# A change to a kernel

A Trainium2 kernel in raw Bass. Each change is traced through the code before it is run; then its result is given, and at the end why.

## The inputs

From the reference program:

~~~python
kernel_name = 'mk_xattn_seq_d1_seqx_r8_1af5b7'
_drawn_inputs = setup_inputs
def setup_inputs(seed: int=0):
    np.random.seed(seed)
    _w = jnp.asarray
    def _rec_inputs():
        import jax
        import jax.numpy as jnp
        _rk = jax.random.key(seed)
        x = -0.0002928 + 1 * jax.random.normal(jax.random.fold_in(_rk, 1), (16, 100, 128), jnp.float32)
        _lenS = 100 - jax.random.randint(jax.random.fold_in(_rk, 7), (16,), 0, max(1, 100 // 4) + 1, jnp.int32)
        _lenS2 = 1444 - jax.random.randint(jax.random.fold_in(_rk, 8), (16,), 0, max(1, 1444 // 4) + 1, jnp.int32)
        _ctx_1024P = jax.random.normal(jax.random.fold_in(_rk, 11), (16, 16, 128), jnp.float32)
        _ctx_1024c = jax.random.dirichlet(jax.random.fold_in(_rk, 511), 0.3 * jnp.ones((16,), jnp.float32), (16, 1444))
        _ctx_1024t = jnp.einsum('bsk,bkd->bsd', _ctx_1024c, _ctx_1024P)
        _ctx_1024t = _ctx_1024t * jax.lax.rsqrt(jnp.mean(jnp.square(_ctx_1024t)) + 1e-12) * 0.953939
        ctx_1024 = -1.39393e-06 + 0.999914 * (_ctx_1024t + 0.3 * jax.random.normal(jax.random.fold_in(_rk, 611), (16, 1444, 128), jnp.float32))
        return (x, ctx_1024)
    x, ctx_1024 = _rec_inputs()
    def _L0_xattn_setup():
        import jax, jax.numpy as jnp
        import numpy as np
        NUM_HEADS = 16
        NEG = jnp.float32(-2 ** 32 + 1)
        key = jax.random.key(seed)
        ks = jax.random.split(key, 6)
        B, S, D = (2, 256, 128)
        init = (2.0 / (D + D)) ** 0.5
        return {'queries': jax.random.normal(ks[0], (B, S, D), jnp.float32), 'keys': jax.random.normal(ks[1], (B, S, D), jnp.float32), 'values': jax.random.normal(ks[2], (B, S, D), jnp.float32), 'Wq': jax.random.normal(ks[3], (D, D), jnp.float32) * init, 'bq': jnp.zeros((D,), jnp.float32), 'Wk': jax.random.normal(ks[4], (D, D), jnp.float32) * init, 'bk': jnp.zeros((D,), jnp.float32), 'Wv': jax.random.normal(ks[5], (D, D), jnp.float32) * init, 'bv': jnp.zeros((D,), jnp.float32)}
    _L0_xattn_all = _L0_xattn_setup()
    _L0_xattn_in = {k: v for k, v in _L0_xattn_all.items() if k in ('Wq', 'bq', 'Wk', 'bk', 'Wv', 'bv')}
    del _L0_xattn_all
    return {'x': x, 'ctx_1024': ctx_1024, 'L0_xattn_Wq': _L0_xattn_in['Wq'], 'L0_xattn_bq': _L0_xattn_in['bq'], 'L0_xattn_Wk': _L0_xattn_in['Wk'], 'L0_xattn_bk': _L0_xattn_in['bk'], 'L0_xattn_Wv': _L0_xattn_in['Wv'], 'L0_xattn_bv': _L0_xattn_in['bv']}
def setup_inputs(seed=0):
    import zlib
    import numpy as np
    out = dict(_drawn_inputs(seed))
    spreads = {'L0_xattn_bq': (0.0, 0.8), 'L0_xattn_bk': (0.0, 2.0), 'L0_xattn_bv': (0.0, 0.1)}
    factors = {}
    for name, (base, spread) in spreads.items():
        noise = np.random.default_rng([zlib.crc32(name.encode()), seed]).standard_normal(out[name].shape)
        drawn = base * np.exp(spread * noise) if base else spread * noise
        out[name] = jnp.asarray(drawn.astype(out[name].dtype))
    for name, factor in factors.items():
        out[name] = (out[name] * factor).astype(out[name].dtype)
    return out
~~~

## The kernel

This version passes the check below. Parts that the changes do not touch are left out, as marked.

~~~python
from contextlib import ExitStack
import concourse.bass as bass
from concourse import mybir
F32 = mybir.dt.float32
F32R = mybir.dt.float32r
I32 = mybir.dt.int32
ALU = mybir.AluOpType
ACT = mybir.ActivationFunctionType
AX = mybir.AxisListType
P = 128
BANK = 512
SLOTS = 4
HEADS = 16
QUAD = 4
PAIR = 2
VCOLS = 32
TILE = 64
SCORE_SLOTS = 3
# ... lines 19 to 36 left out
):
    B, SQ, D = x.shape
    SK = ctxT.shape[2]
    DH = D // HEADS
    SCALE = 1.0 / DH ** 0.5
    KT = -(-SK // P)
    SKP = KT * P
    QUADS = HEADS // QUAD
    PAIRS = HEADS // PAIR
    HALVES = 2
    HALF_PAIRS = PAIRS // HALVES
    HALF_QUADS = QUADS // HALVES
# ... lines 49 to 51 left out
    TCOLS = TILE_HEADS * SQ
    QCOLS = QUAD * SQ
    PCOLS = PAIR * SQ
    VW = D + 1
    VGROUP = 3
    VGROUPS = KT // VGROUP
    KCHUNKS = SKP // BANK
    KPARTS = 4
    KCOLS = SK // KPARTS
    assert KPARTS * KCOLS == SK and KCHUNKS <= KPARTS
    QB = 4
    QGROUPS = B // QB
# ... lines 64 to 67 left out
    SPANS = 4
    SPAN = SQ // SPANS
# ... lines 70 to 75 left out
    V_BANKS = (0, 1, 2, 3)
    Q_SPREAD_BANK = 4
# ... lines 78 to 82 left out
    with ctx:
        def sb(name, shape, dt=F32):
            return ctx.enter_context(nc.sbuf_tensor(name, shape, dt))
        def sem(name):
            return ctx.enter_context(nc.semaphore(name))
        wq_sb = sb("wq_sb", [P, D])
        wk_sb = sb("wk_sb", [P, D])
        wq_mixed = sb("wq_mixed", [P, D])
        wk_mixed = sb("wk_mixed", [P, D])
        wv_sb = sb("wv_sb", [P, VW])
        bq_sb = sb("bq_sb", [P, 1])
        bk_sb = sb("bk_sb", [P, 1])
# ... lines 95 to 101 left out
        queryT = sb("queryT", [P, B * SQ])
        query_rep = sb("query_rep", [P, QUADS, B * SQ], F32R)
        query_bd = sb("query_bd", [P, 2, QUADS, TCOLS], F32R)
        k_raw = sb("k_raw", [P, SKP])
        k_cent = sb("k_cent", [P, SKP])
        k_high = sb("k_high", [P, SK], F32R)
# ... lines 108 to 114 stand in the diff
        probs = sb("probs", [P, PROB_SLOTS, HALF_QUADS, QCOLS])
        turned = sb("turned", [P, HALVES, PAIR, SPANS, VCOLS])
        inv_den = sb("inv_den", [P, HALVES, PAIR, SPANS])
# ... lines 118 to 125 stand in the diff
        ones = sb("ones", [P, P])
        bound_terms = sb("bound_terms", [P, B])
# ... lines 128 to 132 left out
        g_values = values[:, 0].rearrange("p a b c -> p (a b c)")[:, 0:KT * D].rearrange("p (n w) -> p n w", w=D)
        g_mask = probs[:].rearrange("p a b c -> p (a b c)")[:, 0:SKP]
        g_scores = probs[:].rearrange("p a b c -> p (a b c)")[0:SQ, SKP:2 * SKP]
        g_probsT = values[:, 1].rearrange("p a b c -> p (a b c)")[:, 0:KT * P].rearrange("p (n q) -> p n q", q=P)
# ... lines 137 to 145 stand in the diff
        work_ps = psum[:, SCORE_SLOTS * HALF_QUADS + 1, :]
        o_spans = o_ps.rearrange("p (h j g r) -> p h j g r", h=HALVES, j=PAIR, g=SPANS)
        first_xT_loaded = sem("first_xT_loaded")
        xT_loaded = sem("xT_loaded")
        wq_loaded = sem("wq_loaded")
        bq_loaded = sem("bq_loaded")
# ... lines 152 to 158 stand in the diff
        ones_ready = sem("ones_ready")
        table_loaded = sem("table_loaded")
        wq_permuted = sem("wq_permuted")
        wk_permuted = sem("wk_permuted")
        values_zeroed = sem("values_zeroed")
        ident_ready = sem("ident_ready")
# ... lines 165 to 171 stand in the diff
        first_q_selected = sem("first_q_selected")
        first_q_spread = sem("first_q_spread")
# ... lines 174 to 183 stand in the diff
        work_filled = sem("work_filled")
        work_free = sem("work_free")
        k_max_ready = sem("k_max_ready")
        first_k_low = sem("first_k_low")
        k_high_ready = sem("k_high_ready")
        k_cent_ready = sem("k_cent_ready")
        k_low_ready = sem("k_low_ready")
        k_replicated = sem("k_replicated")
# ... lines 192 to 204 left out
        bound_made = sem("bound_made")
        kept_counted = sem("kept_counted")
        selectors_zeroed = sem("selectors_zeroed")
        selectors_ready = sem("selectors_ready")
# ... lines 209 to 214 stand in the diff
        g_prepared = sem("g_prepared")
        g_keys_made = sem("g_keys_made")
# ... lines 217 to 222 left out
        g_copied = sem("g_copied")
        g_summed = sem("g_summed")
# ... lines 225 to 231 stand in the diff
                return 0
            skipped = KPARTS if isinstance(b, int) and b == B - 1 else 0
            return FIRST_WORKS + WORKS * (b - 1) - skipped
        def pairs_loop(eng, first, last, body):
# ... lines 236 to 238 left out
        def general_path(eng, body, after=lambda: None):
            eng.wait_ge(path_chosen, 1)
            passed = eng.value_load(bounded[0:1, 0:1], min_val=0, max_val=B)
            with eng.If(passed < B):
                with nc.Fori(0, B, engines=[eng.engine]) as b:
                    body(b)
# ... lines 245 to 252 stand in the diff
            def load_keys(b, parity):
                sp.dma_start(keyT[:, parity, 0:SK], row(ctxT, b)).then_inc(key_loaded[parity], 16)
            def replicate(parity, source, slots):
                for s in slots:
                    sp.dma_start(k_parts[s:P:SLOTS, parity, :, 0:SK].bitcast(F32),
                                 source[:].bitcast(F32)).then_inc(k_replicated, 16)
            def spread_keys(b, parity):
                sp.wait_ge(k_high_ready, b + 1)
                replicate(parity, k_high, (0, 2))
                sp.wait_ge(k_low_ready, 2 * b + 1)
# ... lines 263 to 265 left out
            def load_residual(b, parity):
                for c in range(HALF_PAIRS):
                    at = c * VCOLS
                    sp.dma_start(residual[at:at + SPAN, parity], by_spans(x, b, c)
                                 ).then_inc(residual_loaded[parity], 16)
            def store(b, parity):
                sp.wait_ge(out_ready, b + 1)
# ... lines 273 to 286 stand in the diff
                sp.dma_start(keyT[:, 0, c * BANK:end], ctxT[0][:, c * BANK:end]
                             ).then_inc(first_keys_loaded[c], 16)
# ... lines 289 to 313 stand in the diff
                    sp.wait_ge(work_filled, works_before(b) + VGROUPS)
                    load_keys(b + 3, 1 - parity)
                sp.wait_ge(out_stored, 16 * HALF_PAIRS * b)
                load_residual(b + 1, 1 - parity)
                if spread:
                    sp.wait_ge(scores_ready, UNITS * (b + 1))
                    spread_keys(b + 2, parity)
            pairs_loop(sp, 1, B - 3, batch)
            batch(B - 3, (B - 3) % 2, load=False)
            batch(B - 2, (B - 2) % 2, load=False, spread=False)
            store(B - 2, B % 2)
# ... lines 325 to 330 stand in the diff
            general_path(sp, general, lambda: sp.wait_ge(g_stored, 16 * B))
        @block.gpsimd
        def _(pool):
            nc.gpsimd.memset(quad_base[:], 1.0).then_inc(base_step, 1)
            pool.wait_ge(base_step, 1)
            nc.gpsimd.affine_select(out=quad_base[:], in_=quad_base[:], compare_op=ALU.is_equal, fill=0.0, base=0,
                                    pattern=[[-1, QUADS], [-QUADS, 32]], channel_multiplier=1).then_inc(base_step, 1)
# ... lines 338 to 343 left out
            nc.gpsimd.memset(keyT[:, :, SK:SKP], 0.0).then_inc(pads_zeroed, 1)
            nc.gpsimd.memset(wv_sb[:, D:VW], 1.0).then_inc(pads_zeroed, 1)
            nc.gpsimd.memset(ident[:], 0.0).then_inc(ident_ready, 1)
            pool.wait_ge(ident_ready, 1)
            nc.gpsimd.affine_select(out=ident[:], in_=ident[:], compare_op=ALU.not_equal, fill=1.0, base=0,
                                    pattern=[[-1, P]], channel_multiplier=1).then_inc(ident_ready, 1)
# ... lines 350 to 374 stand in the diff
            nc.scalar.activation(unused[:], ones[:, 0:1], ACT.Exp).then_inc(table_loaded, 1)
            act.wait_ge(bq_loaded, 16)
# ... lines 377 to 385 left out
            def spread_first(c, quads):
                end = min((c + 1) * BANK, SK)
                for t in quads:
                    act.wait_ge(first_k_selected, c * QUADS + t + 1)
# ... lines 390 to 414 left out
        def _(pe):
            def work(index):
                if not isinstance(index, int) or index > 0:
                    pe.wait_ge(work_free, index)
            def project_keys(bank, parity, at, to):
                for m in range(0, P, VCOLS):
                    mm = nc.tensor.matmul(bank[m:m + VCOLS, 0:to - at], wk_mixed[:, m:m + VCOLS],
                                          keyT[:, parity, at:to], start=True, stop=True)
                return mm
            def project_values(bank, parity, g, n):
                at = (g * VGROUP + n) * P
                for m in range(0, P, VCOLS):
                    mm = nc.tensor.matmul(bank[m:m + VCOLS, n * VW:(n + 1) * VW],
                                          keyT[:, parity, at + m:at + m + VCOLS], wv_sb[:], start=True, stop=True)
                return mm
            def prepare(b, parity, k, index):
                if k == 0:
                    pe.wait_ge(key_loaded[parity], 8 * (b - parity) + 16 * parity)
                work(index)
                if k < KPARTS:
                    mm = project_keys(work_ps, parity, k * KCOLS, (k + 1) * KCOLS)
                else:
# ... lines 437 to 442 stand in the diff
                    if u == 0:
                        pe.wait_ge(first_k_spread, QUADS)
                        pe.wait_ge(first_q_spread, TILE_HEADS)
                elif u == 0:
                    pe.wait_ge(k_replicated, 16 * SLOTS * b)
# ... lines 448 to 450 left out
                for n in range(HALF_QUADS):
                    t = half * HALF_QUADS + n
                    for j in range(TILES):
                        rows = slice(j * TILE, (j + 1) * TILE)
                        mm = nc.tensor.matmul(scores_ps[:, u % SCORE_SLOTS, j, n * TCOLS:(n + 1) * TCOLS],
                                              k_parts[rows, parity, t, kt * P:(kt + 1) * P],
                                              query_bd[rows, parity, t, :], start=True, stop=True)
                mm.then_inc(scores_ready, 1)
            def value_products(b, parity, u):
# ... lines 460 to 465 left out
                for c in range(HALF_PAIRS):
                    n, tile = divmod(c, TILES)
                    mm = nc.tensor.matmul(
                        o_spans[c * VCOLS:(c + 1) * VCOLS, half, :, :, 0:SPAN],
                        values[:, parity, kt, half * HALF_PAIRS + c, :],
                        probs[:, u % PROB_SLOTS, tile, n * PCOLS:(n + 1) * PCOLS].rearrange(
                            "p (j g r) -> p j g r", j=PAIR, r=SPAN),
# ... lines 473 to 483 stand in the diff
                used = works_before(b)
                side = FIRST_SIDE_WORK if first else LAST_SIDE_WORK if last else SIDE_WORK
                def next_scores(u):
                    if u < UNITS:
                        scores(b, parity, u)
                    elif not last:
                        scores(b + 1, 1 - parity, u - UNITS)
# ... lines 491 to 508 stand in the diff
                    if last and cycle == CYCLES // 2 + 1:
# ... lines 510 to 512 left out
                return used
# ... lines 514 to 520 stand in the diff
                                 start=True, stop=True).then_inc(checks_summed, 1)
            def count_batches():
                pe.wait_ge(check_step, 4)
                nc.tensor.matmul(work_ps[0:1, 0:1], batch_checks[:, 3:4], ones[0:B, 0:1],
                                 start=True, stop=True).then_inc(checks_summed, 1)
            def project_queries(g):
                nc.tensor.matmul(psum[:, Q_BANKS[g], 0:QB * SQ], wq_mixed[:], xT_sb[:, g * QB * SQ:(g + 1) * QB * SQ],
                                 start=True, stop=True).then_inc(q_projected, 1)
            def first_scores(u):
                if u < EARLY_UNITS:
                    pe.wait_ge(first_evacuated, KCHUNKS + (u + 1) * HALF_QUADS)
                scores(0, 0, u)
            def select(bank, t, high, low, high_kind, low_kind):
                nc.tensor.matmul(bank, selectors[:, t, high_kind], high, start=True, stop=False)
                return nc.tensor.matmul(bank, selectors[:, t, low_kind], low, start=False, stop=True)
# ... lines 536 to 538 left out
            pe.wait_ge(wq_permuted, 1)
            pe.wait_ge(first_xT_loaded, 16)
            project_queries(0)
            pe.wait_ge(wk_permuted, 1)
            for c in range(KCHUNKS):
                pe.wait_ge(first_keys_loaded[c], 16)
                project_keys(psum[:, K_BANKS[c], :], 0, c * BANK, min((c + 1) * BANK, SK)).then_inc(first_projected, 1)
# ... lines 546 to 552 stand in the diff
            for g in range(1, QGROUPS):
                project_queries(g)
            def first_values(g):
                if g > 0:
                    pe.wait_ge(first_evacuated, g)
                for n in range(VGROUP):
                    mm = project_values(psum[:, V_BANKS[g], :], 0, g, n)
                mm.then_inc(first_projected, 1)
# ... lines 561 to 595 left out
            used = batch(B - 1, 1, last=True)
            def general(b):
# ... lines 598 to 608 left out
                with nc.Fori(0, HEADS, engines=[pe.engine]) as h:
# ... lines 610 to 612 left out
                    for c in range(KCHUNKS):
                        mm = nc.tensor.matmul(psum[0:SQ, c, :], g_query, g_keys[:, c * BANK:(c + 1) * BANK],
# ... lines 615 to 617 left out
                    for kt in range(KT):
                        c, m = divmod(kt, BANK // P)
                        mm = nc.tensor.transpose(psum[:, KCHUNKS + c, m * P:m * P + SQ],
# ... lines 621 to 623 left out
                    for kt in range(KT):
                        mm = nc.tensor.matmul(work_ps[0:SQ, 0:DH], g_probsT[:, kt, 0:SQ],
                                              g_values[:, kt, bass.ds(h * DH, DH)],
                                              start=(kt == 0), stop=(kt == KT - 1))
                    mm.then_inc(g_summed, 1)
            general_path(pe, general)
        @block.vector
        def _(dve):
            v = nc.vector
            def read_keys(b, c, index, before=True):
                step = KCOLS if before else BANK
                at, to = c * step, min((c + 1) * step, SK)
                filled, free, bank = (work_filled, work_free, work_ps) if before else \
                    (first_projected, first_evacuated, psum[:, K_BANKS[c], :])
                if c == 0 and before:
                    dve.wait_ge(k_high_ready, b)
                    dve.wait_ge(k_cent_ready, b)
# ... lines 641 to 664 stand in the diff
                dve.wait_ge(filled, index + 1)
                work = bank[:, 0:VGROUP * VW].rearrange("p (n w) -> p n w", w=VW)
                v.tensor_scalar(keep[:, g * VGROUP:(g + 1) * VGROUP], work[:, :, D], 0.0, None, ALU.not_equal
                                ).then_inc(keep_ready, 1)
                v.tensor_tensor(v_biased[:, g], work[:, :, 0:D],
                                bv_sb[:].unsqueeze(1).to_broadcast([P, VGROUP, D]), ALU.add
                                ).then_inc(free, 1)
            def mask_values(b, parity, g, index, before=True):
                dve.wait_ge(keep_ready, VGROUPS * b + g + 1)
                dve.wait_ge(work_free if before else first_evacuated, index + 1)
                for n in range(VGROUP):
                    kt = g * VGROUP + n
                    v.tensor_scalar(values[:, parity, kt, :, 0:PAIR * DH],
                                    v_biased[:, g, n].rearrange("p (a w) -> p a w", w=PAIR * DH),
                                    0.0, keep[:, kt:kt + 1], ALU.max, ALU.mult).then_inc(v_ready, 1)
            def finish_values(b, parity, g, index):
                read_values(b, g, index)
                mask_values(b, parity, g, index)
            def finish_keep(b, parity):
                v.tensor_copy(values[:, parity, :, :, PAIR * DH],
                              keep[:].unsqueeze(2).to_broadcast([P, KT, PAIRS])).then_inc(v_ready, 1)
                at = slice(b, b + 1) if isinstance(b, int) else bass.ds(b, 1)
# ... lines 687 to 696 left out
            def turn_outputs(b):
                dve.wait_ge(pv_done, UNITS * (b + 1))
                v.transpose(turned[:].rearrange("p h j g w -> p (h j g w)"), o_ps).then_inc(o_copied, 1)
            def finish_outputs(b, parity):
                at = slice(b, b + 1) if isinstance(b, int) else bass.ds(b, 1)
                dve.wait_ge(o_copied, b + 1)
                v.tensor_scalar(inv_den[:], turned[:, :, :, :, PAIR * DH], DEN_FLOOR, None, ALU.max).then_inc(den_read, 1)
# ... lines 704 to 707 left out
                v.tensor_tensor(i, i, row_mask[:, :, at].rearrange("p g a -> p (g a)").unsqueeze(1).to_broadcast(
                    [P, HALVES * PAIR, SPANS]), ALU.mult).then_inc(den_masked, 1)
                dve.wait_ge(den_masked, b + 1)
                for j in range(PAIR):
                    v.tensor_tensor(o_norm[:, :, :, j * DH:(j + 1) * DH], turned[:, :, j, :, j * DH:(j + 1) * DH],
                                    inv_den[:, :, j].unsqueeze(3).to_broadcast([P, HALVES, SPANS, DH]),
                                    ALU.mult).then_inc(o_half_normed, 1)
# ... lines 715 to 730 stand in the diff
                    dve.wait_ge(k_cent_ready, b + 1)
                    low_keys(k_low_ready, slice(0, SK // 2))
# ... lines 733 to 765 stand in the diff
                    finish_outputs(b - 1, 1 - parity)
                    return
                for g in range(VGROUPS):
                    finish_values(b + 1, 1 - parity, g, used + g)
                    if g < 2:
                        finish_keys(b + 1, g)
                    elif g == 2:
# ... lines 773 to 805 stand in the diff
                                selectors[:, :, Q_HIGH, :, 0].bitcast(F32).rearrange("p t (j d) -> p t j d", d=DH),
                                AX.X, ALU.add).then_inc(selectors_ready, 1)
            def mix_columns(target, source, done):
                v.tensor_copy(target[:].rearrange("d (i t) -> d i t", t=QUADS),
                              source[:].rearrange("d (t i) -> d i t", t=QUADS)).then_inc(done, 1)
            v.memset(ones[:], 1.0).then_inc(ones_ready, 1)
# ... lines 812 to 833 stand in the diff
            dve.wait_ge(k_cent_ready, 1)
            dve.wait_ge(wv_loaded, 32)
            low_keys(first_k_low, slice(0, BANK))
            read_values(0, 0, KCHUNKS, False)
            read_values(0, 1, KCHUNKS + 1, False)
            low_keys(first_k_low, slice(BANK, 2 * BANK))
            read_values(0, 2, KCHUNKS + 2, False)
            read_values(0, 3, KCHUNKS + 3, False)
            low_keys(k_low_ready, slice(2 * BANK, SK))
            dve.wait_ge(values_zeroed, 1)
# ... lines 844 to 854 stand in the diff
            batch(B - 2, (B - 2) % 2, keys=False)
            batch(B - 1, 1, last=True)
            dve.wait_ge(checks_summed, 1)
            v.tensor_reduce(batch_checks[:, 0:1], work_ps[0:B, 0:HEADS], AX.X, ALU.max).then_inc(check_step, 1)
# ... lines 859 to 867 left out
            v.tensor_copy(bounded[:], work_ps[0:1, 0:1]).then_inc(path_chosen, 1)
# ... lines 869 to 872 left out
            def general(b):
                at = bass.ds(b, 1)
# ... lines 875 to 890 left out
                with nc.Fori(0, HEADS, engines=[dve.engine]) as h:
# ... lines 892 to 900 left out
                    v.tensor_tensor(g_scores, g_scores, g_mask[0:SQ], ALU.add).then_inc(g_masked, 1)
                    dve.wait_ge(g_masked, 4 * n + 2)
                    v.tensor_reduce(g_stat[:, 0:1], g_scores[:, 0:SK], AX.X, ALU.max).then_inc(g_masked, 1)
                    dve.wait_ge(g_masked, 4 * n + 3)
                    v.memset(g_scores[:, SK:SKP], 0.0)
                    v.tensor_scalar(g_stat[:, 1:2], g_stat[:, 0:1], -1.0, None, ALU.mult).then_inc(g_masked, 1)
# ... lines 907 to 909 left out
                    for c in range(KCHUNKS):
                        m = BANK // P
                        ins = v.tensor_copy(g_probsT[:, c * m:(c + 1) * m, 0:SQ],
                                            psum[:, KCHUNKS + c, :].rearrange("p (n q) -> p n q", q=P)[:, :, 0:SQ])
                    ins.then_inc(g_copied, 1)
                    dve.wait_ge(g_summed, n + 1)
                    dve.wait_ge(g_inverted, n + 1)
# ... lines 917 to 924 stand in the diff
def kernel(**inputs):
# ... lines 926 to 947 left out
~~~

## The check

Each version is built for the chip and then run in the instruction-level simulator with its race detector on. The run must end, and the outputs must be finite and agree with the reference within bounds. A version can fail by a data race, a semaphore race, a deadlock, NaN or inf, wrong values, a read of memory that it has not written, or a refusal by the build. The simulator fills memory that was never written with NaN and refuses most reads of bytes that still belong to an earlier tile.

## Change 1, to the kernel above

~~~diff
--- before.py
+++ after.py
@@ -108,7 +108,9 @@
         k_low = sb("k_low", [P, SK], F32R)
         k_parts = sb("k_parts", [P, 2, QUADS, SKP], F32R)
         k_chunk_max = sb("k_chunk_max", [P, KPARTS])
-        k_max = sb("k_max", [P, 2])
+        k_max = sb("k_max", [P, B])
+        late_high = sb("late_high", [P, QGROUPS - 1, QB * SQ], F32R)
+        late_low = sb("late_low", [P, QGROUPS - 1, QB * SQ], F32R)
         v_biased = sb("v_biased", [P, VGROUPS, VGROUP, D])
         keep = sb("keep", [P, KT])
         values = sb("values", [P, 2, KT, PAIRS, VCOLS])
@@ -118,8 +120,7 @@
         o_norm = sb("o_norm", [P, HALVES, SPANS, PAIR * DH])
         residual = sb("residual", [P, 2, HALVES, SPANS, PAIR * DH])
         row_mask = sb("row_mask", [P, SPANS, B])
-        x_sb = sb("x_sb", [SQ, B, D])
-        q_sum = sb("q_sum", [SQ, B])
+        row_pick = turned[0:SQ].rearrange("q h j g w -> q (h j) (g w)")
         q_mask = sb("q_mask", [SQ, B])
         q_max = sb("q_max", [P, B])
         head_sum = sb("head_sum", [P, HEADS])
@@ -137,9 +138,10 @@
         g_query = turned[:].rearrange("p h j g w -> p (h j g w)")[:, 0:SQ]
         g_out = o_norm[0:SQ].rearrange("q h g e -> q (h g e)")
         g_stat = sb("g_stat", [SQ, 4])
+        g_x = v_biased[0:SQ, 0, 0, :]
         xT_sb = values[:, 1].rearrange("p a b c -> p (a b c)")[:, 0:B * SQ]
-        q_high = k_parts[:, 1, 0:QGROUPS, 0:QB * SQ]
-        q_low = k_parts[:, 1, 0:QGROUPS, QB * SQ:2 * QB * SQ]
+        q_high = k_parts[:, 1, 0, 0:QB * SQ]
+        q_low = k_parts[:, 1, 1, 0:QB * SQ]
         psum = ctx.enter_context(nc.psum_tensor("psum", [P, SCORE_SLOTS * HALF_QUADS + 2, BANK], F32))
         scores_ps = psum[:, 0:SCORE_SLOTS * HALF_QUADS, :].rearrange("p (a b) c -> p a b c", b=HALF_QUADS)
         o_ps = psum[:, SCORE_SLOTS * HALF_QUADS, :]
@@ -152,7 +154,6 @@
         bk_loaded = sem("bk_loaded")
         wk_loaded = sem("wk_loaded")
         wv_loaded = sem("wv_loaded")
-        x_loaded = sem("x_loaded")
         first_keys_loaded = [sem(f"first_keys_loaded{c}") for c in range(KCHUNKS)]
         key_loaded = [sem("even_keys_loaded"), sem("odd_keys_loaded")]
         pads_zeroed = sem("pads_zeroed")
@@ -165,7 +166,6 @@
         mask_step = sem("mask_step")
         q_projected = sem("q_projected")
         q_relued = sem("q_relued")
-        q_high_ready = sem("q_high_ready")
         q_split = sem("q_split")
         base_step = sem("base_step")
         selectors_made = sem("selectors_made")
@@ -174,10 +174,11 @@
         first_k_selected = sem("first_k_selected")
         first_k_spread = sem("first_k_spread")
         q_replicated = sem("q_replicated")
-        q_summed = sem("q_summed")
-        q_masked = sem("q_masked")
+        rows_picked = sem("rows_picked")
+        late_high_ready = sem("late_high_ready")
+        late_split = sem("late_split")
+        late_replicated = sem("late_replicated")
         q_maxed = sem("q_maxed")
-        rows_masked = sem("rows_masked")
         residual_loaded = [sem("even_residual_loaded"), sem("odd_residual_loaded")]
         first_projected = sem("first_projected")
         first_evacuated = sem("first_evacuated")
@@ -209,6 +210,7 @@
         checks_summed = sem("checks_summed")
         check_step = sem("check_step")
         path_chosen = sem("path_chosen")
+        g_x_loaded = sem("g_x_loaded")
         g_loaded = sem("g_loaded")
         g_projected = sem("g_projected")
         g_values_projected = sem("g_values_projected")
@@ -225,7 +227,8 @@
         g_head_done = sem("g_head_done")
         g_out_made = sem("g_out_made")
         g_stored = sem("g_stored")
-        FIRST_WORKS = KPARTS + VGROUPS + KPARTS
+        SUMS = 1
+        FIRST_WORKS = SUMS + KPARTS + VGROUPS + KPARTS + 1
         WORKS = VGROUPS + KPARTS
         def works_before(b):
             if isinstance(b, int) and b == 0:
@@ -245,8 +248,6 @@
                 after()
         def row(ap, b):
             return ap[b] if isinstance(b, int) else ap[bass.ds(b, 1)].rearrange("a p n -> (a p) n")
-        def x_rows(b):
-            return x_sb[:, b, :] if isinstance(b, int) else x_sb[:, bass.ds(b, 1), :].rearrange("q a d -> q (a d)")
         block = ctx.enter_context(nc.Block())
         @block.sync
         def _(sp):
@@ -273,14 +274,6 @@
                 for c in range(HALF_PAIRS):
                     at = c * VCOLS
                     sp.dma_start(by_spans(out, b, c), residual[at:at + SPAN, parity]).then_inc(out_stored, 16)
-            def spread_masks():
-                sp.wait_ge(q_masked, 1)
-                sp.wait_ge(pads_zeroed, 4)
-                for c in range(HALF_PAIRS):
-                    for g in range(SPANS):
-                        at = c * VCOLS
-                        sp.dma_start(row_mask[at:at + SPAN, g, :], q_mask[g * SPAN:(g + 1) * SPAN, :]
-                                     ).then_inc(rows_masked, 16)
             sp.dma_start(wk_sb[:], Wk).then_inc(wk_loaded, 16)
             for c in range(KCHUNKS):
                 end = min((c + 1) * BANK, SK)
@@ -289,25 +282,29 @@
             sp.dma_start(wv_sb[:, 0:D], Wv).then_inc(wv_loaded, 16)
             sp.dma_start(bv_sb[:], bv.to_broadcast([P, D])).then_inc(wv_loaded, 16)
             load_keys(1, 1)
-            sp.dma_start(x_sb[:], x.rearrange("b q d -> q b d")).then_inc(x_loaded, 16)
-            sp.wait_ge(q_relued, 2)
-            for ready, count, source, slots in ((q_high_ready, 1, q_high, (0, 1)), (q_split, 3, q_low, (2, 3))):
+            sp.wait_ge(pads_zeroed, 4)
+            sp.wait_ge(first_evacuated, KCHUNKS)
+            load_residual(0, 0)
+            load_residual(1, 1)
+            for ready, count, source, slots in ((q_relued, 2, q_high, (0, 1)), (q_split, 2, q_low, (2, 3))):
                 sp.wait_ge(ready, count)
                 for n in slots:
-                    sp.dma_start(query_rep[n:P:SLOTS].rearrange("p t (g n) -> p t g n", n=QB * SQ).bitcast(F32),
+                    sp.dma_start(query_rep[n:P:SLOTS, :, 0:QB * SQ].bitcast(F32),
                                  source.bitcast(F32)).then_inc(q_replicated, 16)
             sp.wait_ge(first_evacuated, KCHUNKS + VGROUPS)
             load_keys(2, 0)
             sp.wait_ge(first_q_selected, 1)
             sp.wait_ge(q_replicated, 16 * SLOTS)
             spread_keys(1, 1)
-            spread_masks()
-            load_residual(0, 0)
-            load_residual(1, 1)
-            sp.wait_ge(work_filled, KPARTS + VGROUPS)
+            sp.wait_ge(work_filled, SUMS + KPARTS + VGROUPS)
             load_keys(3, 1)
             sp.wait_ge(scores_ready, UNITS)
             spread_keys(2, 0)
+            for ready, source, slots in ((late_high_ready, late_high, (0, 1)), (late_split, late_low, (2, 3))):
+                sp.wait_ge(ready, 1)
+                for n in slots:
+                    sp.dma_start(query_rep[n:P:SLOTS, :, QB * SQ:].bitcast(F32),
+                                 source[:].rearrange("p g n -> p (g n)").bitcast(F32)).then_inc(late_replicated, 16)
             def batch(b, parity, load=True, spread=True):
                 store(b - 1, 1 - parity)
                 if load:
@@ -325,6 +322,7 @@
             store(B - 1, 1 - B % 2)
             sp.wait_ge(out_stored, 16 * HALF_PAIRS * B)
             def general(b):
+                sp.dma_start(g_x, row(x, b)).then_inc(g_x_loaded, 16)
                 sp.dma_start(keyT[:, 0, 0:SK], row(ctxT, b)).then_inc(g_loaded, 16)
                 sp.wait_ge(g_out_made, b + 1)
                 sp.dma_start(row(out, b), g_out).then_inc(g_stored, 16)
@@ -350,25 +348,29 @@
             pool.wait_ge(ident_ready, 2)
             nc.gpsimd.memset(values[:, 0, :, :, PAIR * DH + 1:], 0.0).then_inc(values_zeroed, 1)
             nc.gpsimd.memset(k_parts[:, :, :, SK:SKP].bitcast(F32), 0.0).then_inc(pads_zeroed, 1)
-            nc.gpsimd.memset(residual[:], 0.0)
-            nc.gpsimd.memset(row_mask[:], 0.0).then_inc(pads_zeroed, 1)
+            nc.gpsimd.memset(residual[:], 0.0).then_inc(pads_zeroed, 1)
+            nc.gpsimd.memset(row_pick, 1.0).then_inc(rows_picked, 1)
+            pool.wait_ge(rows_picked, 1)
+            nc.gpsimd.affine_select(out=row_pick, in_=row_pick, compare_op=ALU.is_equal, fill=0.0, base=0,
+                                    pattern=[[-SPAN, SPANS], [0, HALF_PAIRS], [-1, VCOLS]], channel_multiplier=1
+                                    ).then_inc(rows_picked, 1)
             pool.wait_ge(first_evacuated, KCHUNKS + VGROUPS)
-            pool.wait_ge(q_projected, QGROUPS)
+            pool.wait_ge(work_filled, SUMS)
             nc.gpsimd.memset(values[:, 1, :, :, PAIR * DH + 1:], 0.0).then_inc(values_zeroed, 1)
         @block.scalar
         def _(act):
-            act.dma_start(wq_sb[:], Wq).then_inc(wq_loaded, 16)
+            act.dma_start(bk_sb[:], bk.rearrange("(t i) o -> i t o", t=QUADS), allow_slow_non_contiguous=True
+                          ).then_inc(bk_loaded, 16)
             act.dma_start(xT_sb[:, 0:QB * SQ].rearrange("p (b q) -> p b q", b=QB), xT[:, 0:QB, :]
                           ).then_inc(first_xT_loaded, 16)
+            act.dma_start(wq_sb[:], Wq).then_inc(wq_loaded, 16)
             act.dma_start(bq_sb[:], bq.rearrange("(t i) o -> i t o", t=QUADS), allow_slow_non_contiguous=True
                           ).then_inc(bq_loaded, 16)
-            act.dma_start(bk_sb[:], bk.rearrange("(t i) o -> i t o", t=QUADS), allow_slow_non_contiguous=True
-                          ).then_inc(bk_loaded, 16)
             act.dma_start(xT_sb[:, QB * SQ:].rearrange("p (b q) -> p b q", q=SQ), xT[:, QB:, :]
                           ).then_inc(xT_loaded, 16)
             def relu_queries(g):
                 act.wait_ge(q_projected, g + 1)
-                for target in (queryT[:, g * QB * SQ:(g + 1) * QB * SQ], q_high[:, g, :])[0:2 if g == 0 else 1]:
+                for target in (queryT[:, g * QB * SQ:(g + 1) * QB * SQ], q_high)[0:2 if g == 0 else 1]:
                     nc.scalar.activation(target, psum[:, Q_BANKS[g], 0:QB * SQ], ACT.Relu, bias=bq_sb[:]
                                          ).then_inc(q_relued, 1)
             act.wait_ge(ones_ready, 1)
@@ -437,6 +439,19 @@
                     for n in range(VGROUP):
                         mm = project_values(work_ps, parity, k - KPARTS, n)
                 mm.then_inc(work_filled, 1)
+            def sum_queries(index):
+                work(index)
+                for b in range(B):
+                    mm = nc.tensor.matmul(work_ps[0:SQ, b:b + 1], xT_sb[:, b * SQ:(b + 1) * SQ], ones[:, 0:1],
+                                          start=True, stop=True)
+                mm.then_inc(work_filled, 1)
+            def pick_rows(index):
+                work(index)
+                pe.wait_ge(rows_picked, 2)
+                for g in range(SPANS):
+                    mm = nc.tensor.matmul(work_ps[:, g * B:(g + 1) * B], row_pick[:, g, :], q_mask[:],
+                                          start=True, stop=True)
+                mm.then_inc(work_filled, 1)
             def scores(b, parity, u):
                 kt, half = divmod(u, HALVES)
                 if isinstance(b, int) and b == 0:
@@ -473,11 +488,12 @@
                         start=(u == 0), stop=(kt == KT - 1), skip_group_check=True)
                 mm.then_inc(pv_done, 1)
             NEXT, AFTER = 1, 2
+            SUM, ROWS = -1, -2
             KEYS = tuple((c, AFTER) for c in range(KPARTS))
             VALUES = tuple((KPARTS + g, NEXT) for g in range(VGROUPS))
             SIDE_WORK = tuple((step,) for step in VALUES + KEYS)
-            FIRST_SIDE_WORK = (((0, NEXT),), ((1, NEXT), (2, NEXT)), ((3, NEXT), VALUES[0]), VALUES[1:2], VALUES[2:3],
-                               (VALUES[3], KEYS[0]), KEYS[1:3], KEYS[3:4])
+            FIRST_SIDE_WORK = (((SUM, NEXT), (0, NEXT)), ((1, NEXT), (2, NEXT)), ((3, NEXT), VALUES[0]), VALUES[1:2],
+                               VALUES[2:3], (VALUES[3], KEYS[0]), KEYS[1:3], (KEYS[3], (ROWS, NEXT)))
             LAST_SIDE_WORK = ((),) * CYCLES
             assert CYCLES == len(SIDE_WORK) == len(FIRST_SIDE_WORK) == len(LAST_SIDE_WORK)
             def batch(b, parity, first=False, last=False, keys=True):
@@ -491,18 +507,25 @@
                 def side_work(step):
                     nonlocal used
                     k, ahead = step
-                    if keys or ahead == NEXT:
+                    if k == SUM:
+                        sum_queries(used)
+                        used = used + 1
+                    elif k == ROWS:
+                        pick_rows(used)
+                        used = used + 1
+                    elif keys or ahead == NEXT:
                         prepare(b + ahead, (parity + ahead) % 2, k, used)
                         used = used + 1
                 for cycle in range(CYCLES):
                     units = range(cycle * CYCLE, (cycle + 1) * CYCLE)
-                    for step in side[cycle][:-1]:
+                    early = 0 if first and cycle == 0 else max(len(side[cycle]) - 1, 0)
+                    for step in side[cycle][:early]:
                         side_work(step)
                     for u in units:
                         next_scores(u + LEAD)
                     if first and cycle == 0:
                         pe.wait_ge(first_k_spread, KCHUNKS * QUADS)
-                    for step in side[cycle][-1:]:
+                    for step in side[cycle][early:]:
                         side_work(step)
                     if last and cycle == CYCLES // 2:
                         check_batches(used)
@@ -514,7 +537,7 @@
             def check_batches(used):
                 pe.wait_ge(selectors_ready, 1)
                 work(used)
-                pe.wait_ge(bound_made, B)
+                pe.wait_ge(bound_made, 1)
                 nc.tensor.matmul(work_ps[0:B, 0:HEADS], bound_terms[:], head_sum[:], start=True, stop=True)
                 pe.wait_ge(kept_counted, B)
                 nc.tensor.matmul(work_ps[0:B, HEADS:HEADS + 1], kept_keys[:], ones[:, 0:1],
@@ -546,7 +569,7 @@
             pe.wait_ge(selectors_made, 1)
             pe.wait_ge(q_split, 1)
             for t in range(QUADS):
-                mm = select(psum[:, Q_SPREAD_BANK, t * SQ:(t + 1) * SQ], t, q_high[:, 0, 0:SQ], q_low[:, 0, 0:SQ],
+                mm = select(psum[:, Q_SPREAD_BANK, t * SQ:(t + 1) * SQ], t, q_high[:, 0:SQ], q_low[:, 0:SQ],
                             Q_HIGH, Q_LOW)
             mm.then_inc(first_q_selected, 1)
             pe.wait_ge(xT_loaded, 16)
@@ -641,24 +664,28 @@
                 dve.wait_ge(filled, index + 1)
                 v.tensor_scalar(k_raw[:, at:to], bank[:, 0:to - at], bk_sb[:], None,
                                 ALU.add, ALU.max, accum_out=k_chunk_max[:, c:c + 1]).then_inc(free, 1)
-            def max_keys(b, parity, used, before=True):
+            def of_batch(ap, b):
+                return ap[:, b:b + 1] if isinstance(b, int) else ap[:, bass.ds(b, 1)]
+            def max_keys(b, used, before=True):
                 dve.wait_ge(work_free if before else first_evacuated, used)
-                v.tensor_reduce(k_max[:, parity:parity + 1], k_chunk_max[:, 0:KPARTS if before else KCHUNKS],
+                v.tensor_reduce(of_batch(k_max, b), k_chunk_max[:, 0:KPARTS if before else KCHUNKS],
                                 AX.X, ALU.max).then_inc(k_max_ready, 1)
                 dve.wait_ge(k_max_ready, 2 * b + 1)
-                v.tensor_scalar(k_max[:, parity:parity + 1], k_max[:, parity:parity + 1], 0.0, None, ALU.max
+                v.tensor_scalar(of_batch(k_max, b), of_batch(k_max, b), 0.0, None, ALU.max
                                 ).then_inc(k_max_ready, 1)
                 dve.wait_ge(k_max_ready, 2 * b + 2)
-            def center_keys(target, parity, done):
-                v.tensor_scalar(target[:, 0:SK], k_raw[:, 0:SK], 0.0, k_max[:, parity:parity + 1], ALU.max, ALU.subtract
+            def center_keys(target, b, done):
+                v.tensor_scalar(target[:, 0:SK], k_raw[:, 0:SK], 0.0, of_batch(k_max, b), ALU.max, ALU.subtract
                                 ).then_inc(done, 1)
             def low_keys(done, at=slice(0, SK)):
                 v.tensor_tensor(k_low[:, at], k_cent[:, at], k_high[:, at].bitcast(F32), ALU.subtract
                                 ).then_inc(done, 1)
-            def bound_scores(b, parity):
-                at = slice(b, b + 1) if isinstance(b, int) else bass.ds(b, 1)
-                v.tensor_tensor(bound_terms[:, at], k_max[:, parity:parity + 1], q_max[:, at], ALU.mult
-                                ).then_inc(bound_made, 1)
+            def bound_scores():
+                v.tensor_reduce(q_max[:], queryT[:].rearrange("p (b q) -> p b q", b=B), AX.X, ALU.max
+                                ).then_inc(q_maxed, 1)
+                dve.wait_ge(q_maxed, 1)
+                dve.wait_ge(k_max_ready, 2 * B)
+                v.tensor_tensor(bound_terms[:], k_max[:], q_max[:], ALU.mult).then_inc(bound_made, 1)
             def read_values(b, g, index, before=True):
                 filled, free, bank = (work_filled, work_free, work_ps) if before else \
                     (first_projected, first_evacuated, psum[:, V_BANKS[g], :])
@@ -715,16 +742,12 @@
                 dve.wait_ge(o_half_normed, PAIR * (b + 1))
                 dve.wait_ge(residual_loaded[parity], 8 * HALF_PAIRS * (b - parity) + 16 * HALF_PAIRS)
                 v.tensor_tensor(residual[:, parity], residual[:, parity], o_norm[:], ALU.add).then_inc(out_ready, 1)
-            def split_keys(b, parity, used):
-                max_keys(b, parity, used)
-                if not isinstance(b, int) or b > 1:
-                    turn_outputs(b - 2)
-                if isinstance(b, int) and b == 1:
-                    dve.wait_ge(first_k_selected, KCHUNKS * QUADS)
-                else:
-                    dve.wait_ge(k_replicated, 16 * SLOTS * (b - 1))
-                center_keys(k_high, parity, k_high_ready)
-                center_keys(k_cent, parity, k_cent_ready)
+            def split_keys(b, used):
+                max_keys(b, used)
+                turn_outputs(b - 2)
+                dve.wait_ge(k_replicated, 16 * SLOTS * (b - 1))
+                center_keys(k_high, b, k_high_ready)
+                center_keys(k_cent, b, k_cent_ready)
             def finish_keys(b, part):
                 if part == 0:
                     dve.wait_ge(k_high_ready, b + 1)
@@ -733,33 +756,38 @@
                 else:
                     low_keys(k_low_ready, slice(SK // 2, SK))
             def first_batch():
-                read_keys(1, 0, 0)
-                max_queries()
-                for c in range(1, KPARTS):
-                    read_keys(1, c, c)
-                split_keys(1, 1, KPARTS)
+                mask_queries(0)
+                used = SUMS
+                for c in range(KPARTS):
+                    read_keys(1, c, used + c)
+                used = used + KPARTS
+                max_keys(1, used)
+                dve.wait_ge(first_k_selected, KCHUNKS * QUADS)
+                center_keys(k_high, 1, k_high_ready)
+                read_values(1, 0, used)
+                center_keys(k_cent, 1, k_cent_ready)
+                dve.wait_ge(values_zeroed, 2)
+                mask_values(1, 1, 0, used)
                 finish_keys(1, 0)
+                read_values(1, 1, used + 1)
                 finish_keys(1, 1)
-                dve.wait_ge(values_zeroed, 2)
-                used = KPARTS
-                for g in range(VGROUPS):
-                    finish_values(1, 1, g, used + g)
-                    if g in (0, 1):
-                        sum_queries(g)
-                    elif g == 2:
-                        mask_queries()
+                mask_values(1, 1, 1, used + 1)
+                finish_values(1, 1, 2, used + 2)
                 dve.wait_ge(mask_step, 1 + QUAD)
                 dve.wait_ge(q_replicated, 16 * SLOTS)
                 spread_queries(1, 1)
+                finish_values(1, 1, 3, used + 3)
                 finish_keep(1, 1)
-                bound_scores(0, 0)
-                bound_scores(1, 1)
-                sum_heads()
                 used = used + VGROUPS
-                for c in range(KPARTS):
-                    read_keys(2, c, used + c)
-                split_keys(2, 0, used + KPARTS)
-                dve.wait_ge(rows_masked, 16 * HALF_PAIRS * SPANS)
+                read_keys(2, 0, used)
+                high_queries()
+                read_keys(2, 1, used + 1)
+                read_keys(2, 2, used + 2)
+                low_late_queries()
+                read_keys(2, 3, used + 3)
+                used = used + KPARTS
+                read_rows(used)
+                split_keys(2, used)
             def batch(b, parity, last=False, keys=True):
                 used = works_before(b)
                 if last:
@@ -773,33 +801,33 @@
                         finish_outputs(b - 1, 1 - parity)
                 spread_queries(b + 1, 1 - parity)
                 finish_keep(b + 1, 1 - parity)
-                bound_scores(b + 1, 1 - parity)
                 used = used + VGROUPS
                 if keys:
                     for c in range(KPARTS):
                         read_keys(b + 2, c, used + c)
-                    split_keys(b + 2, parity, used + KPARTS)
+                    split_keys(b + 2, used + KPARTS)
                 else:
+                    bound_scores()
+                    sum_heads()
                     turn_outputs(b)
-            def sum_queries(part):
-                rows = slice(part * B // 2, (part + 1) * B // 2)
-                dve.wait_ge(x_loaded, 16)
-                v.tensor_reduce(q_sum[:, rows], x_sb[:, rows], AX.X, ALU.add).then_inc(q_summed, 1)
-            def mask_queries():
-                dve.wait_ge(q_summed, 2)
-                v.tensor_scalar(q_mask[:], q_sum[:], 0.0, None, ALU.not_equal).then_inc(q_masked, 1)
-            def max_queries():
-                v.tensor_reduce(q_max[:], queryT[:].rearrange("p (b q) -> p b q", b=B), AX.X, ALU.max
-                                ).then_inc(q_maxed, 1)
-                dve.wait_ge(q_maxed, 1)
-            def low_queries(groups, at):
-                relued = queryT[:].rearrange("p (g n) -> p g n", n=QB * SQ)
-                v.tensor_tensor(q_low[:, groups, at], relued[:, groups, at], q_high[:, groups, at].bitcast(F32),
-                                ALU.subtract).then_inc(q_split, 1)
+            def mask_queries(index):
+                dve.wait_ge(work_filled, index + 1)
+                v.tensor_scalar(q_mask[:], work_ps[0:SQ, 0:B], 0.0, None, ALU.not_equal).then_inc(work_free, 1)
+            def read_rows(index):
+                dve.wait_ge(work_filled, index + 1)
+                v.tensor_copy(row_mask[:].rearrange("p g b -> p (g b)"), work_ps[:, 0:SPANS * B]).then_inc(work_free, 1)
+            def low_first_queries(at):
+                v.tensor_tensor(q_low[:, at], queryT[:, at], q_high[:, at].bitcast(F32), ALU.subtract
+                                ).then_inc(q_split, 1)
             def high_queries():
-                v.tensor_copy(q_high[:, 1:QGROUPS, :],
-                              queryT[:].rearrange("p (g n) -> p g n", n=QB * SQ)[:, 1:QGROUPS, :]
-                              ).then_inc(q_high_ready, 1)
+                dve.wait_ge(q_relued, 1 + QGROUPS)
+                v.tensor_copy(late_high[:].rearrange("p g n -> p (g n)"), queryT[:, QB * SQ:]
+                              ).then_inc(late_high_ready, 1)
+            def low_late_queries():
+                dve.wait_ge(late_high_ready, 1)
+                v.tensor_tensor(late_low[:].rearrange("p g n -> p (g n)"), queryT[:, QB * SQ:],
+                                late_high[:].rearrange("p g n -> p (g n)").bitcast(F32), ALU.subtract
+                                ).then_inc(late_split, 1)
             def sum_heads():
                 dve.wait_ge(selectors_made, 1)
                 v.tensor_reduce(head_sum[:].rearrange("p (t j) -> p t j", t=QUADS),
@@ -812,22 +840,22 @@
             v.memset(selectors[:].bitcast(F32), 0.0).then_inc(selectors_zeroed, 1)
             dve.wait_ge(base_step, 2)
             dve.wait_ge(selectors_zeroed, 1)
+            dve.wait_ge(wk_loaded, 16)
+            mix_columns(wk_mixed, wk_sb, wk_permuted)
+            dve.wait_ge(wq_loaded, 16)
+            mix_columns(wq_mixed, wq_sb, wq_permuted)
             for kind, copies in ((Q_HIGH, slice(0, 2)), (Q_LOW, slice(2, 4)),
                                  (K_HIGH, slice(0, SLOTS, 2)), (K_LOW, slice(1, SLOTS, 2))):
                 ins = v.tensor_copy(selectors[:, :, kind, :, copies],
                                     quad_base[:].unsqueeze(3).to_broadcast([P, QUADS, 32, 2]))
             ins.then_inc(selectors_made, 1)
-            dve.wait_ge(wq_loaded, 16)
-            mix_columns(wq_mixed, wq_sb, wq_permuted)
-            dve.wait_ge(wk_loaded, 16)
-            mix_columns(wk_mixed, wk_sb, wk_permuted)
             dve.wait_ge(bk_loaded, 16)
             read_keys(0, 0, 0, False)
             dve.wait_ge(q_relued, 2)
-            low_queries(slice(0, 1), slice(0, SQ))
+            low_first_queries(slice(0, SQ))
             for c in range(1, KCHUNKS):
                 read_keys(0, c, c, False)
-            max_keys(0, 0, KCHUNKS, False)
+            max_keys(0, KCHUNKS, False)
             center_keys(k_high, 0, k_high_ready)
             center_keys(k_cent, 0, k_cent_ready)
             dve.wait_ge(k_high_ready, 1)
@@ -844,11 +872,7 @@
             for g in range(VGROUPS):
                 mask_values(0, 0, g, KCHUNKS + g, False)
             finish_keep(0, 0)
-            dve.wait_ge(q_relued, 1 + QGROUPS)
-            high_queries()
-            low_queries(slice(0, 1), slice(SQ, QB * SQ))
-            dve.wait_ge(q_high_ready, 1)
-            low_queries(slice(1, QGROUPS), slice(0, QB * SQ))
+            low_first_queries(slice(SQ, QB * SQ))
             first_batch()
             pairs_loop(dve, 1, B - 3, batch)
             batch(B - 3, (B - 3) % 2)
@@ -917,8 +941,9 @@
                     v.tensor_scalar(g_out[:, bass.ds(h * DH, DH)], work_ps[0:SQ, 0:DH], g_stat[:, 3:4], None,
                                     ALU.mult).then_inc(g_head_done, 1)
                 dve.wait_ge(g_head_done, HEADS * (b + 1))
+                dve.wait_ge(g_x_loaded, 16 * (b + 1))
                 v.scalar_tensor_tensor(out=g_out, in0=g_out, scalar=q_mask[:, at],
-                                       in1=x_rows(b),
+                                       in1=g_x,
                                        op0=ALU.mult, op1=ALU.add).then_inc(g_out_made, 1)
                 dve.wait_ge(g_stored, 16 * (b + 1))
             general_path(dve, general)
~~~

### Trace

1. Inventory, in diff order.
- Buffers: `k_max` grows from 2 to B=16 columns; `late_high` and `late_low` are added at [128,3,400]. `x_sb` and `q_sum` go, and `row_pick` aliases `turned[0:SQ]`. `g_x` aliases `v_biased`, and `q_high`/`q_low` shrink to the 400 columns of group 0.
- Semaphores: `x_loaded`, `q_high_ready`, `q_summed`, `q_masked` and `rows_masked` go. `rows_picked`, `late_high_ready`, `late_split`, `late_replicated` and `g_x_loaded` come.
- Work counts: `SUMS = 1`, and `FIRST_WORKS` becomes 14.
- SP: `spread_masks` goes, residual loads move earlier, query replication is split into early and late columns, and the general path loads `g_x`.
- Pool: residual memset increments, `row_pick` is built, and the second values memset waits on `work_filled`.
- ACT: DMA order changes, and the `q_high` target has no group index.
- PE: `sum_queries` and `pick_rows` are added to side work, with a new `early` split; `check_batches` waits for `bound_made` 1.
- DVE: key maxima per batch, one bound computation at the end, first batch reordered, late query split, column mixing moved earlier.

2. Work indices. PE issues SUM 0, keys of batch 1 at 1-4, values of batch 1 at 5-8, keys of batch 2 at 9-12, and ROWS at 13: 14 works. DVE runs `mask_queries(0)`, `read_keys` 1-4, `max_keys(1, 5)`, `read_values` 5-8, `read_keys` 9-12, `read_rows(13)`, and `split_keys(2, 13)`. Each consumer increments `work_free` once. Batch 1 starts at `FIRST_WORKS + WORKS * 0` = 14, which agrees. SP's wait for batch 1 values is now 1+4+4 = 9, after index 8. Counts match.

3. Does SUM write bank 7 too early? For cycle 0, `early` is 0, so both steps follow `pe.wait_ge(first_k_spread, KCHUNKS * QUADS)`. The former first work in the bank stood behind that same wait. `ones` is ordered too: ACT waits for `ones_ready`, and later spreads the first keys, on which PE waits. The operands are [128,100] and [128,1], giving [100,1] at partition 0, and single start/stop matmuls keep the other columns' data, as the Trainium skill's PSUM page states that only bits are cleared.

4. `xT_sb` lies in `values[:, 1]`. Does the Pool memset hit it while PE reads? Pool has `pool.wait_ge(work_filled, SUMS)`, raised by the last of 16 sum matmuls; projections of groups 1-3 precede them on PE, whose matmuls complete in program order. DVE waits `values_zeroed` 2 before `mask_values(1, 1, 0, used)`. Closed.

5. `row_pick`: [100,4,128] with pattern counts 4*4*32 = 512 per partition, selecting p = 25g+w. For w<25 that is the right row. For w=25..31 it picks a row of the next span, but those partitions are outside `residual[at:at + SPAN]` in stores. PE waits `rows_picked` 2 and, through `work(13)`, for the mask. `turn_outputs(0)` overwrites `turned` only after `read_rows` has waited `work_filled` 14. The alias is ordered.

6. `pads_zeroed`: keyT, wv, k_parts, residual make 4. SP waits 4 before loading residuals, so the memset is ordered with them. `row_mask` needs no memset since `read_rows` writes all 64 columns on 128 partitions.

7. Early query split. ACT's first two relus raise `q_relued` to 2. DVE makes `q_low` in columns 0:100, then 100:400, raising `q_split` to 2; SP waits exactly 2. Destination [32,4,400] takes 51200 elements, as does the source [128,400]. `spread_keys(1, 1)` overwrites those bytes only after `q_replicated` 64 and `first_q_selected`. Fine.

8. First-batch waiting. SP's `spread_keys(1, 1)` needs `k_high_ready` 2 and `k_low_ready` 3; DVE gives them before any wait that depends on batch 1 replication. `split_keys(2, ...)` waits `k_replicated` 64, given by that replication. No cycle appears. SP then needs batch 2 low keys, which DVE produces in batch 1, without waiting for the late query DMAs.

9. Bounds. `bound_scores` runs once, in `batch(B - 2, keys=False)`, and waits `k_max_ready` 32; maxima for batches 0..15 are made by then. `bound_made` reaches 1 and PE waits 1. `sum_heads` also runs there, raising `selectors_ready`. `max_queries` follows `high_queries`' wait for `q_relued` 5. Consistent.

10. Late queries. `high_queries` waits `q_relued` 1+4 = 5 (2+3 relus), writes `late_high`; `low_late_queries` waits `late_high_ready` 1. SP waits each, then issues four DMAs into `query_rep[n:P:SLOTS, :, QB * SQ:]`, each `.then_inc(late_replicated, 16)`, for a final 64. Who waits on it? The name is new, so no unchanged omitted line can hold it, and the diff contains only its `sem(...)` and this increment. No engine waits.

11. Who reads the bytes? `spread_queries`' body is left out; its guard `dve.wait_ge(q_replicated, 16 * SLOTS)` before `spread_queries(1, 1)` and the buffer's name place the read of `query_rep` in it. That guard formerly covered all 1600 columns and now covers batches 0-3. `batch(1)` and `batch(2)` spread batches 2 and 3. `batch(3)` calls `spread_queries(4, ...)`, reading columns 400:500, and `batch(14)` reads 1500:1600. These belong to the late DMAs.

12. Can another chain order them? SP issues `spread_keys(3, ...)` after the late DMAs, and `split_keys(4, ...)` in batch 2 waits `k_replicated` 192, before the batch 4 read. Those are other DMAs' completions. The Trainium skill's DMA page says an increment is strongly ordered behind earlier writes of the same SDMA engine, so with all 16 engines in both the data has probably landed. The same page also says that completion is not FIFO per issuing engine and that same-queue placement is no substitute for the first DMA's semaphore. SP never waits on the late DMAs before later ones either. So no semaphore edge joins write and read; timing would usually give right values, but the accesses are unordered for a detector.

13. Space and general path: 9600 bytes per partition come for the late pair and 56 for `k_max`, 8192+64 go; a total cannot be formed. `g_x` has its own wait of 16*(b+1), and `g_out_made` holds back the next trip's reuse.

14. Weighing: counts, aliases and the first batch hold. The remaining fault is the unconsumed `late_replicated`: a DVE read of `query_rep` from batch 4 on against the late SP DMA writes. The forecast is a data race, with a pass possible only if same-queue DMA order is credited through `k_replicated`.

Verdict before the run: it fails with a data race (chance of passing: 21 in 100).

### Result

The version passed the check.

## Why change 1 passed

A near version failed with a data race:

~~~text
PsumBankConflict: PSUM bank conflict (core 0): Activation READ(psum) and the earlier PE WRITE(psum) both use PSUM bank 7, partitions 0-31, and nothing orders them: the earlier instruction is PE instruction #128 and engine Activation is only synchronized with PE instructions through #117.
Prior Instruction I-1023 :  PE Matmult out=[dt.float32@psum_set+3594:[[4096, 100], [1, 1]]] in=[dt.float32@ones_set:[[128, 128], [1, 1]], dt.float32@values_set+4072:[[6144, 128], [1, 100]]] start_tensor_calc=True stop_tensor_calc=True tile_size=(128, 128) tile_position=(0, 0) 
[cut]
~~~

From that version to this one:

~~~diff
--- before.py
+++ after.py
@@ -519,5 +519,6 @@
                 for cycle in range(CYCLES):
                     units = range(cycle * CYCLE, (cycle + 1) * CYCLE)
-                    for step in side[cycle][:-1]:
+                    early = 0 if first and cycle == 0 else max(len(side[cycle]) - 1, 0)
+                    for step in side[cycle][:early]:
                         side_work(step)
                     for u in units:
@@ -525,5 +526,5 @@
                     if first and cycle == 0:
                         pe.wait_ge(first_k_spread, KCHUNKS * QUADS)
-                    for step in side[cycle][-1:]:
+                    for step in side[cycle][early:]:
                         side_work(step)
                     if last and cycle == CYCLES // 2:
~~~

The place most open to breaking is PSUM bank 7, `work_ps`, at the first new work. In the near version `side[cycle][:-1]` ran the `SUM` step of cycle 0 before `pe.wait_ge(first_k_spread, KCHUNKS * QUADS)`, and only `(0, NEXT)` came after it. `work(0)` waits for nothing.

The message names that step. Output offset 3594 is 7*512+10, and input offset 4072 is 3072+10*100, the start of `xT_sb` plus ten batches. It is thus the `sum_queries` matmul for b = 10, with `ones` as the other operand. The Activation read of bank 7 is likely an evacuation of the first key spread, since `first_k_spread` orders it.

Here `early` is 0 for that cycle, so `side[cycle][early:]` puts both steps behind the wait. In the kernel before the change, the single step `((0, NEXT),)` already stood there. The deciding rule is in the message and the PSUM page: two engines on one bank and quadrant must be ordered.

The late queries also hold. `late_replicated` has no waiter, but DVE waits for `k_replicated` 192 in `split_keys(4, ...)` before `spread_queries(4, ...)`, and `spread_keys(3, ...)` is issued after the late DMAs. That the checker credits this chain is likely, not named by any message.

The trace in hindsight. Step 12 went wrong. It found the chain through `dve.wait_ge(k_replicated, 16 * SLOTS * (b - 1))` and then dismissed it as "other DMAs' completions", assuming that only `late_replicated` could order the bytes.

The shapes settle more. Both the late copies and the `k_parts` copies pair 32 destination partitions with 128 source partitions, so by the DMA page's rule each uses k = 16. The increment is a strongly ordered write, landing after every earlier write of that SDMA engine. The count 192 is the full sum for batches 1 to 3, because `spread_keys(4, ...)` cannot start before that `split_keys`. The page's warning about completion order concerns a later DMA with fewer engines; its advice to wait on the first DMA's own semaphore is still not followed. Chip behaviour is not run.

Step 3 closed the near version's fault correctly. Step 9 misnames the order: `max_queries` is removed, and `bound_scores` does that reduction, long after the wait in `high_queries`. Step 5 is slightly off for the last span: with g = 3 and w = 25..31 there is no row to pick, so those columns are zero, which is harmless for the reason it gives. Step 14 carries the error of step 12 into the forecast.

To carry over. When a new DMA's semaphore has no waiter, work out whether a later DMA of the same queue, on the same SDMA engines and waited to its full count, already covers it. When a step is put ahead of the first use of a shared PSUM bank, check on which side of that bank's guarding wait it lands.
